# A change to a kernel

A Trainium2 kernel in raw Bass. Each change is traced through the code before it is run; then its result is given, and at the end why.

## The inputs

From the reference program:

~~~python
kernel_name = 'mk_xattn_ffn_d2_seqx_r4_b40b0f'
~~~

The reference program's inputs, by name, type and shape:

~~~text
x: float32 [2, 1024, 256]
ctx_1024: float32 [2, 77, 256]
mask_BxS2_bf1: bool [2, 77]
L0_xattn_Wq: float32 [256, 256]
L0_xattn_bq: float32 [256]
L0_xattn_Wk: float32 [256, 256]
L0_xattn_bk: float32 [256]
L0_xattn_Wv: float32 [256, 256]
L0_xattn_bv: float32 [256]
L0_xattn_Wo: float32 [256, 256]
L0_xattn_bo: float32 [256]
L0_xattn_rk_table: float32 [257, 16]
L0_xattn_rv_table: float32 [257, 16]
L0_ffn_router_weight: float32 [8, 256]
L0_ffn_router_bias: float32 [8]
L0_ffn_gate_up_proj: float32 [8, 256, 1024]
L0_ffn_gate_up_bias: float32 [8, 1024]
L0_ffn_down_proj: float32 [8, 512, 256]
L0_ffn_down_bias: float32 [8, 256]
L1_xattn_ln_x_g: float32 [256]
L1_xattn_ln_x_b: float32 [256]
L1_xattn_ln_l_g: float32 [256]
L1_xattn_ln_l_b: float32 [256]
L1_xattn_qn_g: float32 [64]
L1_xattn_kn_g: float32 [64]
L1_xattn_Wq: float32 [256, 1024]
L1_xattn_Wkv: float32 [256, 2048]
L1_xattn_Wout: float32 [1024, 256]
L1_xattn_bout: float32 [256]
L1_ffn_Wg: float32 [256, 8]
L1_ffn_W1: float32 [8, 256, 1024]
L1_ffn_b1: float32 [8, 1024]
L1_ffn_W2: float32 [8, 1024, 256]
L1_ffn_b2: float32 [8, 256]
~~~

## The kernel

This version passes the check below. Parts that the changes do not touch are left out, as marked.

~~~python
from contextlib import ExitStack, contextmanager
import concourse.bass as bass
from concourse import mybir
import numpy as np
F32 = mybir.dt.float32
F32R = mybir.dt.float32r
BF16 = mybir.dt.bfloat16
I32 = mybir.dt.int32
U32 = mybir.dt.uint32
U8 = mybir.dt.uint8
ALU = mybir.AluOpType
ACT = mybir.ActivationFunctionType
AX = mybir.AxisListType
P = 128
BATCH, SEQ, E = 2, 1024, 256
CTX = 77
TOKENS = BATCH * SEQ
TILES = TOKENS // P
EC = E // P
# ... lines 20 to 33 left out
BANK = 512
# ... lines 35 to 39 left out
H1, D1 = 16, 64
KEYS = SEQ + CTX
KT_TILES = SEQ // P + 1
PAIRS = H1 // 2
# ... lines 44 to 50 left out
        self.engine, self.sem, self.n = engine, sem, 0
# ... lines 52 to 57 left out
def layer_norm(nc, name, src, dst, ident, dstT=None, gain=None, shift=None, store=None):
    with phase(nc) as ctx:
        sb = lambda n, s, d=F32: ctx.enter_context(nc.sbuf_tensor(f"{name}_{n}", s, d))
        sem = lambda n: nc.alloc_semaphore(f"{name}_{n}")
# ... lines 62 to 66 left out
        turned = [ctx.enter_context(nc.psum_tensor(f"{name}_turned{i}", [P, EC, P], F32)) for i in range(4)]
# ... lines 68 to 70 left out
        block = ctx.enter_context(nc.Block())
# ... lines 72 to 92 left out
        def _(pool):
            nc.gpsimd.memset(exponent[:, :], -0.5).then_inc(exponent_set, 1)
            pool.wait_ge(exponent_set, 1)
            for g in range(TILES // LN_GROUP):
                pool.wait_ge(variance_done, g + 1)
                cols = slice(g * LN_GROUP, (g + 1) * LN_GROUP)
                nc.gpsimd.tensor_tensor(rstd[:, cols], variance[:, cols], exponent[:, cols], ALU.pow).then_inc(rstd_done, 1)
        @block.tensor
        def _(pe):
            for t in range(TILES if dstT is not None else 0):
                pe.wait_ge(dst_done, t + 1)
                if t >= 4:
                    pe.wait_ge(copied, t - 3)
                for c in range(EC):
                    ins = nc.tensor.transpose(turned[t % 4][:, c, :], dst[:, t, c * P:(c + 1) * P], ident[:, :])
                ins.then_inc(turned_done, 1)
# ... lines 109 to 121 left out
        def _(sp):
            if store is not None:
                rows, stored = store
                for t in range(TILES):
                    sp.wait_ge(dst_done, t + 1)
                    sp.dma_start(rows[t * P:(t + 1) * P, :], dst[:, t, :]).then_inc(stored, 16)
# ... lines 128 to 130 left out
        block = ctx.enter_context(nc.Block())
        @block.sync
        def _(sp):
            sp.dma_start(xres[:, :, :], x.rearrange("b (t p) e -> p (b t) e", p=P)).then_inc(x_loaded, 16)
            sp.dma_start(ident[:, :], ident_in).then_inc(x_loaded, 16)
            sp.wait_ge(x_loaded, 32)
def layer0_attention(nc, I, xres, ident):
    with phase(nc) as ctx:
        sb = lambda n, s, d=F32: ctx.enter_context(nc.sbuf_tensor(f"a0_{n}", s, d))
        sem = lambda n: nc.alloc_semaphore(f"a0_{n}")
# ... lines 141 to 188 left out
            step, bias_ready, tails = sem2("step"), sem2("bias_ready"), sem2("tails")
# ... lines 190 to 192 left out
            def _(sp):
                sp.wait_ge(tails, 1)
                sp.dma_start(rv[:, :, :, GROUP - 1, 0:D0], I["rel_v"]).then_inc(rv_loaded, 16)
                sp.wait_ge(zeroed, 1)
                for n in range(NN):
                    sp.dma_start(prob_d[n].rearrange("p j h -> p (j h)"), zeros[:, :]).then_inc(cleared, 16)
                sp.wait_ge(cleared, 16 * NN)
                sp.wait_ge(rv_loaded, 16)
            @block.gpsimd
            def _(pool):
                nc.gpsimd.memset(zeros[:, :], 0.0).then_inc(zeroed, 1)
                nc.gpsimd.memset(vpacked[:, :, :, :, :], 0.0)
# ... lines 205 to 223 left out
                            ins = nc.tensor.matmul(pq[i % 4][:, :], W["Wq"][:, c, g * P:(g + 1) * P],
                                                   xnT[:, c, n * BANK:(n + 1) * BANK], start=c == 0, stop=c == EC - 1)
# ... lines 226 to 284 left out
        probT = sb("probT", [P, 2, TURN, P])
        rsum = sb("rsum", [P, H0])
        O = sb("O", [P, H0, D0])
        OT = sb("OT", [P, EC, P])
        yb = sb("yb", [P, E])
        ps = ctx.enter_context(nc.psum_tensor("a0_ps", [P, SB, BANK], F32))
        pt = [ctx.enter_context(nc.psum_tensor(f"a0_pt{i}", [P, TURN, P], F32)) for i in range(2)]
        po = ctx.enter_context(nc.psum_tensor("a0_po", [P, H0, V0], F32))
        py = ctx.enter_context(nc.psum_tensor("a0_py", [P, BANK], F32))
# ... lines 294 to 298 left out
        p_stored, t_done, t_out, pt_used = (sem(n) for n in ("p_stored", "t_done", "t_out", "pt_used"))
        o_out, ot_done, ot_out, y_done, y_out = (sem(n) for n in ("o_out", "ot_done", "ot_out", "y_done", "y_out"))
        step = sem("step")
# ... lines 302 to 328 left out
        block = ctx.enter_context(nc.Block())
# ... lines 330 to 349 left out
        def _(pool):
            for h, key, keys, c, row in PLACES:
                nc.gpsimd.dma_start(vpacked[row:row + keys, c, :, h - first_head[c], :],
                                    vones[key:key + keys, 1, :, h, :]).then_inc(v_placed, 16)
            pool.wait_ge(v_placed, 16 * len(PLACES))
# ... lines 355 to 428 left out
            def project_outputs(i):
                pe.wait_ge(ot_out, i + 1)
                for c in range(EC):
                    ins = nc.tensor.matmul(py[:, E:2 * E], OT[:, c, :], Wo[:, c, :], start=c == 0, stop=c == EC - 1)
                ins.then_inc(y_done, 1)
# ... lines 434 to 514 left out
            def normalise(i):
                dve.wait_ge(pt_used, round_ends[value_order[i]])
                if i:
                    dve.wait_ge(ot_done, i)
                s.after(nc.vector.reciprocal(rsum[:, :], po[:, :, D0]))
                nc.vector.tensor_tensor(O[:, :, :], po[:, :, 0:D0],
                                        rsum[:, :].unsqueeze(2).to_broadcast([P, H0, D0]), ALU.mult).then_inc(o_out, 1)
            def add_outputs(i):
                t = value_order[i]
                dve.wait_ge(y_done, i + 1)
                nc.vector.tensor_tensor(yb[:, :], py[:, E:2 * E], bo[:, :], ALU.add).then_inc(y_out, 1)
                dve.wait_ge(y_out, i + 1)
                s.after(nc.vector.tensor_tensor(xres[:, t, :], xres[:, t, :], yb[:, :], ALU.add))
# ... lines 528 to 539 left out
        sb = lambda n, s, d=F32: ctx.enter_context(nc.sbuf_tensor(f"{name}_{n}", s, d))
        sem = lambda n: nc.alloc_semaphore(f"{name}_{n}")
        Wr, br, iota, lane, before = constants
# ... lines 543 to 552 left out
        first = sb("first", [P, TILES])
# ... lines 554 to 562 left out
        part = sb("part", [P, 2, SLOT_COLS], I32)
# ... lines 564 to 578 left out
        step, shifted, exps = sem("step"), sem("shifted"), sem("exps")
        logits_done, masks_done, counts_done, hot_done, inverse_done = (
            sem(n) for n in ("logits_done", "masks_done", "counts_done", "hot_done", "inverse_done"))
        block = ctx.enter_context(nc.Block())
        @block.sync
        def _(sp):
            refill(sp, logits_done, inverse_done)
# ... lines 586 to 603 left out
        def _(act):
            act.wait_ge(shifted, 2)
            nc.scalar.activation(ex[:, :, :], less[:, :, :], ACT.Exp).then_inc(exps, 1)
            nc.scalar.activation(second[:, :], gap[:, :], ACT.Exp).then_inc(exps, 1)
# ... lines 608 to 702 left out
def experts(nc, name, layer, ident, lists, xn_rows, y_rows, up, down, bup, bdown, weights_ready, ff):
# ... lines 704 to 708 left out
    with phase(nc) as ctx:
        sb = lambda n, s, d=F32: ctx.enter_context(nc.sbuf_tensor(f"{name}_{n}", s, d))
        sem = lambda n: nc.alloc_semaphore(f"{name}_{n}")
        ps = lambda n, s: ctx.enter_context(nc.psum_tensor(f"{name}_{n}", s, F32))
# ... lines 713 to 722 left out
        py = ps("py", [P, BANK])
        gathered = [sem(f"gathered{q}") for q in range(GATHERS)]
        scattered = sem("scattered")
        xT_done, xT_out, h_done, h_out, a_done, aT_done, aT_out, y_done, y_out = (
            sem(n) for n in ("xT_done", "xT_out", "h_done", "h_out", "a_done", "aT_done", "aT_out", "y_done", "y_out"))
        step, gate_ready, sig_ready = sem("step"), sem("gate_ready"), sem("sig_ready")
        block = ctx.enter_context(nc.Block())
# ... lines 730 to 853 left out
def combine(nc, name, gates, y_rows, xres, out=None):
    with phase(nc) as ctx:
        got = [ctx.enter_context(nc.sbuf_tensor(f"{name}_got{i}", [P, TOPK, E], F32)) for i in range(4)]
        loaded = [nc.alloc_semaphore(f"{name}_loaded{i}") for i in range(4)]
        added, half = nc.alloc_semaphore(f"{name}_added"), nc.alloc_semaphore(f"{name}_half")
        stored = nc.alloc_semaphore(f"{name}_stored")
        rows = y_rows[0:DUMP, :].rearrange("(k t p) e -> t p k e", k=TOPK, p=P)
        block = ctx.enter_context(nc.Block())
        @block.sync
        def _(sp):
            for t in range(TILES):
                if t >= 4:
                    sp.wait_ge(added, t - 3)
                sp.dma_start(got[t % 4][:, :, :], rows[t]).then_inc(loaded[t % 4], 16)
        @block.scalar
        def _(act):
            if out is not None:
                tiles = out.rearrange("b (t p) e -> (b t) p e", p=P)
                for t in range(TILES):
                    act.wait_ge(added, t + 1)
                    act.dma_start(tiles[t], xres[:, t, :]).then_inc(stored, 16)
                act.wait_ge(stored, 16 * TILES)
        @block.vector
        def _(dve):
            for t in range(TILES):
                dve.wait_ge(loaded[t % 4], 16 * (t // 4 + 1))
                nc.vector.scalar_tensor_tensor(xres[:, t, :], got[t % 4][:, 0, :], gates[:, 0, t:t + 1], xres[:, t, :],
                                               ALU.mult, ALU.add).then_inc(half, 1)
                dve.wait_ge(half, t + 1)
                nc.vector.scalar_tensor_tensor(xres[:, t, :], got[t % 4][:, 1, :], gates[:, 1, t:t + 1], xres[:, t, :],
                                               ALU.mult, ALU.add).then_inc(added, 1)
def mixture(nc, I, xres, ident, layer, out=None):
# ... lines 886 to 892 left out
    y_rows = nc.dram_tensor(f"{name}_y_rows", [DUMP + BLOCKS * P, E], F32).ap()
    with phase(nc) as ctx:
        gates = ctx.enter_context(nc.sbuf_tensor(f"{name}_gates", [P, TOPK, TILES], F32))
        with ExitStack() as c2:
            sb = lambda n, s, d=F32: c2.enter_context(nc.sbuf_tensor(f"{name}_{n}", s, d))
            sem = lambda n: nc.alloc_semaphore(f"{name}_{n}")
# ... lines 899 to 904 left out
            c3 = c2.enter_context(ExitStack())
            sb3 = lambda n, s, d=F32: c3.enter_context(nc.sbuf_tensor(f"{name}_{n}", s, d))
# ... lines 907 to 909 left out
            before = sb3("before", [P, P])
# ... lines 911 to 943 left out
                    (weights_loaded, 16 * (2 * NE + 2)), ff)
        combine(nc, f"{name}c", gates, y_rows, xres, out)
class Pair:
# ... lines 947 to 979 stand in the diff
        attn = outer.enter_context(ExitStack())
        sb = lambda n, s, d=F32: attn.enter_context(nc.sbuf_tensor(f"a1_{n}", s, d))
        sem = lambda n: nc.alloc_semaphore(f"a1_{n}")
        latT = sb("latT", [P, EC, TOKENS])
        ctxT = sb("ctxT", [P, EC, BATCH * CTX])
        valid = sb("valid", [CTX, BATCH])
        gamma = sb("gamma", [P, 1])
        maskf = sb("maskf", [P, BATCH, CTX])
        with ExitStack() as c2:
            sb2 = lambda n, s, d=F32: c2.enter_context(nc.sbuf_tensor(f"a1n_{n}", s, d))
# ... lines 990 to 1021 left out
                def _(pool):
                    nc.gpsimd.memset(expo[:, :], -0.5).then_inc(expo_set, 1)
                    pool.wait_ge(expo_set, 1)
                    pool.wait_ge(var_done, 1)
                    nc.gpsimd.tensor_tensor(rstd[:, :], var[:, :], expo[:, :], ALU.pow).then_inc(rstd_done, 1)
# ... lines 1027 to 1045 left out
                def _(pe):
                    pe.wait_ge(cn_done, BATCH)
                    for b in range(BATCH):
                        for e in range(EC):
                            ins = nc.tensor.transpose(pc[:, e, b, 0:CTX], cn[:, b, e * P:(e + 1) * P], ident[0:CTX, 0:CTX])
                    ins.then_inc(pc_done, 1)
                @block.scalar
                def _(act):
                    act.wait_ge(loaded, 144)
                    act.wait_ge(pc_done, 1)
                    for e in range(EC):
                        nc.scalar.activation(ctxT[:, e, :].rearrange("p (b k) -> p b k", b=BATCH), pc[:, e, :, 0:CTX],
                                             ACT.Identity, bias=cnb[:, e:e + 1], scale=cng[:, e:e + 1])
            layer_norm(nc, "a1lat", xres, lat, ident)
            layer_norm(nc, "a1ln", lat, lat2, ident, latT, gain=lng, shift=lnb)
            with nc.Block() as block:
                @block.vector
                def _(dve):
# ... lines 1064 to 1066 left out
                    for e in range(EC):
                        x = ctxT[:, e, :].rearrange("p (b k) -> p b k", b=BATCH)
                        y = stand_in[:, e, :].rearrange("p (b k) -> p b k", b=BATCH)
                        first = latT[:, e, :].rearrange("p (b s) -> p b s", b=BATCH)[:, :, 0:1].to_broadcast([P, BATCH, CTX])
                        s.mark(v.tensor_tensor(x, x, maskf[:, :, :], ALU.mult))
                        s.after(v.tensor_tensor(y, first, maskn[:, :, :], ALU.mult))
                        s.after(v.tensor_tensor(x, x, y, ALU.add))
        W2 = KEYS + 1
# ... lines 1075 to 1081 stand in the diff
        kvar, qvar = sb("kvar", [P, KT_TILES * 2]), sb("qvar", [P, S * 2])
        kinv, qinv = sb("kinv", [P, KT_TILES * 2]), sb("qinv", [P, S * 2])
        expo = sb("expo", [P, KT_TILES * 2])
        one = sb("one", [P, 1])
        kdup = sb("kdup", [P, KT_TILES, 2, 2, D1])
        qdup = sb("qdup", [P, S, 2, 2, D1])
# ... lines 1088 to 1160 stand in the diff
                    half, folds = sq.rearrange("p t (h d) -> p (t h) d", h=2), FOLDS
                    for k in range(folds):
                        w = D1 >> (k + 1)
                        g_.tensor_tensor(half[:, :, 0:w], half[:, :, 0:w], half[:, :, w:2 * w], ALU.add).then_inc(summed, 1)
# ... lines 1165 to 1171 left out
                    for h in range(2):
                        src = nat[:, :, h * D1:(h + 1) * D1]
                        scale = inv[:, :].rearrange("p (t h) -> p t h", h=2)[:, :, h:h + 1].to_broadcast([P, tiles, D1])
# ... lines 1175 to 1177 left out
                for k, step in enumerate(QUERY_TURNS):
                    lo = BANK if step.endswith("b") else 0
                    pool.wait_ge(act_freed, count(pair, step, COPIED))
                    q = QHL[:, pair.parity, int(step[1]), lo:lo + BANK]
                    g_.tensor_tensor(q, qgam[:, k % 2, :], one[:, :].to_broadcast([P, BANK]), ALU.mult).then_inc(qhigh, 1)
                    pool.wait_ge(qhigh, n * 4 + (k + 1))
# ... lines 1184 to 1189 stand in the diff
                    body(Pair(i * 2 + r, 0, 0, r), False)
        @block.tensor
        def _(pe):
            t_ = nc.tensor
            def project(out, x, i, parity):
                for c in range(EC):
                    ins = t_.matmul(out, x[:, c, :], W[:, parity, i, c, :], start=c == 0, stop=c == EC - 1)
                return ins
            def piece(pair, step):
                k = PIECES.index(step)
                if k or not (isinstance(pair.g, int) and pair.g == 0):
                    before = PIECES[k - 1]
                    owner = pair if k else Pair(pair.g - 1, 0, 0, 0)
                    if before in COPIED:
                        pe.wait_ge(act_freed, count(owner, before, COPIED))
# ... lines 1205 to 1211 stand in the diff
                if step == "c":
                    project(side[0:CTX, 0:P], ctx, 1, par)
                    ins = project(side[0:CTX, P:2 * P], ctx, 2, par)
                elif len(step) == 2 and step != "Kc":
# ... lines 1216 to 1244 left out
            def turn(pair, u):
                out = slot[u % 2]
                pe.wait_ge(exped, pair.g * UNITS + (u + 1))
                for j in range(S):
                    ins = t_.transpose(out[:, j * P:(j + 1) * P], prob[:, u % 2, j * P:(j + 1) * P], ident[:, :])
                    if j == HALF - 1:
                        ins.then_inc(turned, 1)
# ... lines 1252 to 1309 stand in the diff
                    if first:
                        act.wait_ge(set_up, NSET)
                    else:
                        act.wait_ge(scaled, pair.g * 2 - (1 if step == "Ka" else 0))
                if step in QUERY_TURNS:
                    k = QUERY_TURNS.index(step)
# ... lines 1316 to 1329 stand in the diff
                else:
                    a_.activation(KHL[:, pair.parity, int(step[1]), 0, lo * P:lo * P + BANK], side[:, :], ACT.Copy).then_inc(high, 1)
            def exponentials(pair, u):
                act.wait_ge(peaked, pair.g * UNITS + (u + 1))
# ... lines 1334 to 1356 stand in the diff
                    nxt = ahead(pair, u, 1)
                    if nxt[0]:
# ... lines 1359 to 1378 stand in the diff
                        v.memset(KHL[:, p, h, part, KEYS:W2].bitcast(F32), 0.0).then_inc(padded, 1)
            for i in range(2):
                v.memset(slot[i][:, 2 * BANK:], 0.0).then_inc(padded, 1)
            def peak(pair, u):
                n = (pair.g * UNITS + u) * 3
                part = part_peak[:, u % 2, :]
# ... lines 1385 to 1387 left out
                dve.wait_ge(part_peaked, (pair.g * UNITS + u) * 2 + 2)
                v.tensor_reduce(npeak[:, u % 2:u % 2 + 1], part, AX.X, ALU.max, negate=True).then_inc(peaked, 1)
            def piece(pair, step):
                lo = HALF if step.endswith("b") else 0
                if step in SPLIT:
                    dve.wait_ge(high, count(pair, step, SPLIT))
# ... lines 1394 to 1407 stand in the diff
                    ins.then_inc(dve_freed, 1)
            def bound(pair, step):
                if step in ("Qb", "K0b"):
                    j = int(step == "K0b")
                    var = (kvar, qvar)[j]
# ... lines 1413 to 1461 stand in the diff
                    if nxt[0]:
                        peak(*nxt)
# ... lines 1464 to 1530 stand in the diff
    mixture(nc, I, xres, ident, 1, out)
PHASES = [layer0_attention, layer0_mixture, layer1_attention, layer1_mixture]
def lay_out(inputs):
    a = {n: np.asarray(v) for n, v in inputs.items()}
# ... lines 1535 to 1543 left out
    rows = np.clip(np.arange(BAND)[None, :] - (P - 1) - P * np.arange(NEAR)[:, None], -REACH, REACH) + REACH
# ... lines 1545 to 1558 left out
        out[f"L1_xattn_{n}"] = a[f"L1_xattn_{n}"].reshape(EC, P).T
    for n in ("qn_g", "kn_g"):
        out[f"L1_xattn_{n}"] = np.tile(a[f"L1_xattn_{n}"], 2)[:, None]
# ... lines 1562 to 1569 stand in the diff
    with ExitStack() as ctx:
        xres = ctx.enter_context(nc.sbuf_tensor("xres", [P, TILES, E], F32))
        ident = ctx.enter_context(nc.sbuf_tensor("ident", [P, P], F32))
# ... lines 1573 to 1588 left out
~~~

## The check

Each version is built for the chip and then run in the instruction-level simulator with its race detector on. The run must end, and the outputs must be finite and agree with the reference within bounds. A version can fail by a data race, a semaphore race, a deadlock, NaN or inf, wrong values, a read of memory that it has not written, or a refusal by the build. The simulator fills memory that was never written with NaN and refuses most reads of bytes that still belong to an earlier tile.

## Change 1, to the kernel above

~~~diff
--- before.py
+++ after.py
@@ -947,33 +947,39 @@
     def __init__(self, g, b, hp, parity):
         self.g, self.b, self.hp, self.parity = g, b, hp, parity
     def previous(self):
+        if isinstance(self.g, int):
+            return Pair(self.g - 1, *divmod(self.g - 1, PAIRS), 1 - self.parity) if self.g else None
         return Pair(self.g - 1, self.b, self.hp - 1, 1 - self.parity)
     def next(self):
         if isinstance(self.g, int):
             return Pair(self.g + 1, *divmod(self.g + 1, PAIRS), 1 - self.parity) if self.g + 1 < BATCH * PAIRS else None
         return Pair(self.g + 1, self.b, self.hp + 1, 1 - self.parity)
 UNITS = 2 * (SEQ // P)
-GROUPS = UNITS // 2
+GROUPS = UNITS // 4
 def tile_head(u):
     return u // 4 * 2 + u % 2, u // 2 % 2
+PARTS = [[8, 0], [1, 2], [3, 4], [5, 6, 7]]
 PIECES = ["Ka", "Kb", "c", "Qa", "Qb", "Va", "Vb", "K0a", "K0b", "K1a", "K1b", "Kc", "Q0a", "Q1a", "Q0b", "Q1b"]
 QUERY_TURNS = ["Q0a", "Q1a", "Q0b", "Q1b"]
-COPIED = ["Ka", "Kb", "Qa", "Qb"] + QUERY_TURNS
+COPIED = ["Ka", "Kb", "c", "Qa", "Qb", "Va", "Vb"] + QUERY_TURNS
 SPLIT = [p for p in PIECES if p not in COPIED]
 def count(pair, step, steps):
     return pair.g * len(steps) + (steps.index(step) + 1)
 def ahead(pair, u, by):
     return (pair, u + by) if u + by < UNITS else (pair.next(), u + by - UNITS)
+def group_before(pair, u, by):
+    gi = u // 4 - by
+    return (pair, gi) if gi >= 0 else (pair.previous(), gi + GROUPS)
 def all_pairs(engine, body):
     for b in range(BATCH):
+        first, last = b * PAIRS, (b + 1) * PAIRS - 1
+        body(Pair(first, b, 0, 0))
         with engine.Fori(0, PAIRS // 2 - 1) as i:
-            for r in range(2):
-                body(Pair(i * 2 + (b * PAIRS + r), b, i * 2 + r, r))
-        for hp in (PAIRS - 2, PAIRS - 1):
-            body(Pair(b * PAIRS + hp, b, hp, hp % 2))
+            for r in (1, 2):
+                body(Pair(i * 2 + (first + r), b, i * 2 + r, r % 2))
+        body(Pair(last, b, PAIRS - 1, (PAIRS - 1) % 2))
 def layer1_attention(nc, I, xres, ident):
     with phase(nc) as outer:
-        o_rows = nc.dram_tensor("a1_o_rows", [TOKENS, H1 * D1], F32).ap()
         OC = H1 * D1 // P
         Wout, bout = (outer.enter_context(nc.sbuf_tensor(f"a1o_{n}", s, F32)) for n, s in (("Wout", [P, OC, E]), ("bout", [P, E])))
         w_out_loaded = nc.alloc_semaphore("a1o_w_out_loaded")
@@ -1075,7 +1081,7 @@
         S = SEQ // P
         KHL = sb("KHL", [P, 2, 2, 2, W2], F32R)
         QHL = sb("QHL", [P, 2, 2, SEQ], F32R)
-        VHL = sb("VHL", [P, 2, KT_TILES, 2, 2, D1], F32R)
+        V = sb("V", [P, 2, KT_TILES, 2, D1])
         W = sb("W", [P, 2, 3, EC, P])
         knat, qnat = sb("knat", [P, KT_TILES, P]), sb("qnat", [P, S, P])
         square = sb("square", [P, KT_TILES, P])
@@ -1088,73 +1094,59 @@
         qgam = sb("qgam", [P, 2, BANK])
         npeak = sb("npeak", [P, 2])
         prob = sb("prob", [P, 2, KEYS])
-        probT = sb("probT", [P, 2, 2, KT_TILES, 2, P], F32R)
+        probT = sb("probT", [P, 2, KT_TILES, 2, 2 * P])
         part_peak = sb("part_peak", [P, 2, 2])
         latent_sum = sb("latent_sum", [P, 2])
         masked = sb("masked", [P, CTX])
-        rsum = sb("rsum", [P, 4, 2])
-        fold = sb("fold", [P, D1])
+        rsum = sb("rsum", [P, 2, 2, 2])
+        rwide = sb("rwide", [P, 2, 2, D1])
+        rT = sb("rT", [P, 2 * P])
         OT = sb("OT", [P, 2 * P])
-        O = sb("O", [P, 2, S, P])
         slot = [attn.enter_context(nc.psum_tensor(f"a1_slot{i}", [P, 3 * BANK], F32)) for i in range(2)]
         side = attn.enter_context(nc.psum_tensor("a1_side", [P, BANK], F32))
         po = attn.enter_context(nc.psum_tensor("a1_po", [P, BANK], F32))
-        po_t, po_n = po[:, 0:2 * P], po[:, 2 * P:2 * P + 2 * D1]
+        po_t = po[:, 0:2 * P]
         filled, act_freed, dve_freed = sem("filled"), sem("act_freed"), sem("dve_freed")
         set_up, padded, squared, bounded, powered, scaled, summed = (
             sem(n) for n in ("set_up", "padded", "squared", "bounded", "powered", "scaled", "summed"))
         high, qhigh, qlow, bank_filled, part_peaked, peaked = (
             sem(n) for n in ("high", "qhigh", "qlow", "bank_filled", "part_peaked", "peaked"))
-        exped, turned, probT_high, probT_low, row_summed, weighed, OT_out, folded, rsum_done, o_out = (
-            sem(n) for n in ("exped", "turned", "probT_high", "probT_low", "row_summed", "weighed", "OT_out", "folded",
-                             "rsum_done", "o_out"))
-        o_stored = [sem(f"o_stored{i}") for i in range(2)]
+        exped, turned, probT_act, probT_dve, row_summed, inverted, widened, r_turned, r_out = (
+            sem(n) for n in ("exped", "turned", "probT_act", "probT_dve", "row_summed", "inverted", "widened", "r_turned", "r_out"))
+        weighed, normalised, y_done, added, based = (sem(n) for n in ("weighed", "normalised", "y_done", "added", "based"))
         w_loaded = [sem(f"w_loaded{i}") for i in range(2)]
-        NSET = 9
+        NSET = 3
         FOLDS = D1.bit_length() - 1
         HALF = S // 2
         block = attn.enter_context(nc.Block())
         @block.sync
         def _(sp):
-            def load_weights(b_hp, parity):
-                for i, (name, off) in enumerate((("Wq", 0), ("Wkv", 0), ("Wkv", H1 * D1))):
-                    src = I[f"L1_xattn_{name}"].rearrange("(c p) n -> p c n", p=P)
-                    sp.dma_start(W[:, parity, i, :, :], src[:, :, bass.ds(b_hp * P + off, P)]).then_inc(w_loaded[parity], 16)
+            def load_weights(hp, parity):
+                sp.dma_start(W[:, parity].rearrange("p i c n -> p (i c n)"),
+                             I["L1_xattn_Wpair"][bass.ds(hp, 1)].rearrange("a p i c n -> p (a i c n)")
+                             ).then_inc(w_loaded[parity], 16)
             for i in range(2):
-                sp.sem_inc(o_stored[i], 16)
                 load_weights(i, i)
             def body(pair):
                 if not isinstance(pair.g, int) or pair.g + 2 < BATCH * PAIRS:
                     sp.wait_ge(filled, count(pair, PIECES[-1], PIECES))
                     load_weights((pair.hp + 2) % PAIRS if isinstance(pair.g, int) else pair.hp + 2, pair.parity)
-                sp.wait_ge(o_out, pair.g * GROUPS + (GROUPS + 2))
-                rows = o_rows[pair.b * SEQ:(pair.b + 1) * SEQ, :].rearrange("(t p) n -> p t n", p=P)
-                hp = pair.hp
-                cols = bass.ds(hp * P, P)
-                sp.dma_start(rows[:, :, cols], O[:, pair.parity, :, :]).then_inc(o_stored[pair.parity], 16)
             all_pairs(sp, body)
-            for i in range(2):
-                sp.wait_ge(o_stored[i], 16 * BATCH * PAIRS // 2 + 16)
+            sp.wait_ge(w_loaded[0], 16 * (BATCH * PAIRS // 2 + 1))
+            sp.wait_ge(w_loaded[1], 16 * (BATCH * PAIRS // 2))
         @block.gpsimd
         def _(pool):
             g_ = nc.gpsimd
             g_.memset(expo[:, :], -0.5).then_inc(set_up, 1)
             g_.memset(one[:, :], 1.0).then_inc(set_up, 1)
             g_.memset(knat[:, KT_TILES - 1, :], 0.0).then_inc(set_up, 1)
-            g_.memset(VHL[:, 1].bitcast(F32), 0.0).then_inc(set_up, 1)
-            g_.memset(probT[:, 1].bitcast(F32), 0.0).then_inc(set_up, 1)
-            g_.memset(rsum[:, :, :], 1.0).then_inc(set_up, 1)
-            g_.memset(OT[:, :], 0.0).then_inc(set_up, 1)
             pool.wait_ge(set_up, NSET)
             def body(pair, first):
                 n = pair.g
                 for j, (nat, dup, var, inv, step, last) in enumerate(((knat, kdup, kvar, kinv, "c", "Kc"),
                                                                       (qnat, qdup, qvar, qinv, "Qb", "Q1b"))):
                     tiles = nat.shape[1]
-                    if j == 0:
-                        pool.wait_ge(high, count(pair, step, SPLIT))
-                    else:
-                        pool.wait_ge(act_freed, count(pair, step, COPIED))
+                    pool.wait_ge(act_freed, count(pair, step, COPIED))
                     sq = square[:, 0:tiles, :]
                     g_.tensor_tensor(sq, nat[:, :, :], nat[:, :, :], ALU.mult).then_inc(squared, 1)
                     pool.wait_ge(squared, n * 2 + (j + 1))
@@ -1184,6 +1176,9 @@
                     g_.tensor_tensor(q[D1:, :], qgam[D1:, k % 2, :], q[D1:, :], ALU.subtract).then_inc(qlow, 1)
                     pool.wait_ge(qlow, n * 4 + (k + 1))
             body(Pair(0, 0, 0, 0), True)
+            pool.wait_ge(w_out_loaded, 32)
+            g_.tensor_tensor(xres[:, :, :], xres[:, :, :], bout[:, :].unsqueeze(1).to_broadcast([P, TILES, E]),
+                             ALU.add).then_inc(based, 1)
             body(Pair(1, 0, 0, 1), False)
             with pool.Fori(1, BATCH * PAIRS // 2) as i:
                 for r in range(2):
@@ -1205,7 +1200,7 @@
                     else:
                         pe.wait_ge(dve_freed, count(owner, before, SPLIT))
                 if k == 0:
-                    pe.wait_ge(w_loaded[pair.parity], (pair.g - pair.parity) * 24 + 48)
+                    pe.wait_ge(w_loaded[pair.parity], (pair.g - pair.parity) * 8 + 16)
                 b, par = pair.b, pair.parity
                 ctx = ctxT[:, :, b * CTX:(b + 1) * CTX]
                 lo = HALF if step.endswith("b") else 0
@@ -1252,58 +1247,91 @@
                 t_.transpose(out[0:CTX, SEQ:SEQ + P], prob[:, u % 2, SEQ:KEYS], ident[:, :]).then_inc(turned, 1)
             def weigh(pair, gi, part):
                 if part == 0:
-                    pe.wait_ge(probT_low, (pair.g * GROUPS + gi) * 4 + 5)
-                    pe.wait_ge(o_out, pair.g * GROUPS + (gi + 2))
+                    pe.wait_ge(probT_act, pair.g * UNITS + (gi + 1) * 4)
+                    pe.wait_ge(probT_dve, pair.g * UNITS + (gi + 1) * 4)
+                    if gi or not (isinstance(pair.g, int) and pair.g == 0):
+                        pe.wait_ge(normalised, pair.g * GROUPS + gi)
                     if gi == 0:
-                        pe.wait_ge(dve_freed, count(pair, "Vb", SPLIT))
-                for j in range(KT_TILES):
+                        pe.wait_ge(act_freed, count(pair, "Vb", COPIED))
+                for j in PARTS[part]:
                     rows = P if j < S else CTX
-                    ins = t_.matmul(po_t, VHL[0:rows, pair.parity, j, gi % 2, :, :].rearrange("p a d -> p (a d)"),
-                                    probT[0:rows, gi % 2, part, j, :, :].rearrange("p t q -> p (t q)"),
-                                    start=part == 0 and j == 0, stop=part == 1 and j == S)
-                if part == 1:
+                    for h in range(2):
+                        ins = t_.matmul(po_t[h * D1:(h + 1) * D1, :], V[0:rows, pair.parity, j, h, :], probT[0:rows, gi % 2, j, h, :],
+                                        start=j == PARTS[0][0], stop=j == PARTS[-1][-1])
+                if part == len(PARTS) - 1:
                     ins.then_inc(weighed, 1)
-            def fold_outputs(pair, gi):
-                pe.wait_ge(OT_out, pair.g * GROUPS + (gi + 3))
-                for i in range(2):
-                    ins = t_.matmul(po_n[:, i * D1:(i + 1) * D1], OT[:, i * P:(i + 1) * P], fold[:, :], start=True, stop=True)
-                ins.then_inc(folded, 1)
+            def turn_sums(pair, gi):
+                pe.wait_ge(widened, pair.g * GROUPS + (gi + 1))
+                for t in range(2):
+                    ins = t_.transpose(side[:, t * P:(t + 1) * P],
+                                       rwide[:, t, :, :].rearrange("p h d -> p (h d)"), ident[:, :])
+                ins.then_inc(r_turned, 1)
+            def project_outputs(pair, gi):
+                pe.wait_ge(normalised, pair.g * GROUPS + (gi + 1))
+                for t in range(2):
+                    ins = t_.matmul(side[:, t * E:(t + 1) * E], OT[:, t * P:(t + 1) * P],
+                                    Wout[:, bass.ds(pair.hp, 1), :].rearrange("p a n -> p (a n)"), start=True, stop=True)
+                ins.then_inc(y_done, 1)
             start = Pair(0, 0, 0, 0)
             for step in PIECES:
                 piece(start, step)
             pe.wait_ge(padded, 10)
             score(start, 0)
             score(start, 1)
-            pe.wait_ge(set_up, NSET)
+            pe.wait_ge(w_out_loaded, 32)
             def body(pair):
-                after, before = pair.next(), pair.previous()
+                after = pair.next()
                 for u in range(UNITS):
+                    one_before, two_before = group_before(pair, u, 1), group_before(pair, u, 2)
                     turn(pair, u)
-                    if u % 2 == 0:
-                        fold_outputs(*(pair, u // 2 - 2) if u >= 4 else (before, u // 2 - 2 + GROUPS))
+                    if u % 4 == 1 and two_before[0]:
+                        owner, gi = two_before
+                        if after:
+                            pe.wait_ge(act_freed if PIECES[u - 1] in COPIED else dve_freed,
+                                       count(after, PIECES[u - 1], COPIED if PIECES[u - 1] in COPIED else SPLIT))
+                        else:
+                            pe.wait_ge(r_out, owner.g * GROUPS + (gi + 1))
+                        project_outputs(owner, gi)
+                    if u % 4 == 2 and one_before[0]:
+                        owner, gi = one_before
+                        if after:
+                            pe.wait_ge(act_freed if PIECES[u - 1] in COPIED else dve_freed,
+                                       count(after, PIECES[u - 1], COPIED if PIECES[u - 1] in COPIED else SPLIT))
+                        elif two_before[0]:
+                            pe.wait_ge(added, owner.g * GROUPS + gi)
+                        turn_sums(owner, gi)
+                    if one_before[0]:
+                        weigh(*one_before, u % 4)
                     if after:
+                        if u % 4 == 1 and two_before[0]:
+                            pe.wait_ge(added, two_before[0].g * GROUPS + (two_before[1] + 1))
+                        if u % 4 == 2 and one_before[0]:
+                            pe.wait_ge(r_out, one_before[0].g * GROUPS + (one_before[1] + 1))
                         piece(after, PIECES[u])
-                    weigh(*(pair, u // 2 - 1) if u >= 2 else (before, GROUPS - 1), u % 2)
                     nxt = ahead(pair, u, 2)
                     if nxt[0]:
-                        pe.wait_ge(probT_low, (pair.g * UNITS + u) * 2 + 3)
+                        pe.wait_ge(probT_act, pair.g * UNITS + (u + 1))
+                        pe.wait_ge(probT_dve, pair.g * UNITS + (u + 1))
                         score(*nxt)
             all_pairs(pe, body)
             last = Pair(BATCH * PAIRS - 1, BATCH - 1, PAIRS - 1, (PAIRS - 1) % 2)
-            fold_outputs(last, GROUPS - 2)
-            for part in range(2):
+            pe.wait_ge(r_out, BATCH * PAIRS * GROUPS - 1)
+            project_outputs(last, GROUPS - 2)
+            pe.wait_ge(added, BATCH * PAIRS * GROUPS - 1)
+            turn_sums(last, GROUPS - 1)
+            for part in range(len(PARTS)):
                 weigh(last, GROUPS - 1, part)
-            fold_outputs(last, GROUPS - 1)
+            pe.wait_ge(r_out, BATCH * PAIRS * GROUPS)
+            project_outputs(last, GROUPS - 1)
         @block.scalar
         def _(act):
             a_ = nc.scalar
-            act.sem_inc(OT_out, 1)
             def piece(pair, step):
                 act.wait_ge(filled, count(pair, step, PIECES))
                 first = isinstance(pair.g, int) and pair.g == 0
                 lo = HALF if step.endswith("b") else 0
                 half = side[:, :].rearrange("p (t h d) -> p t h d", h=2, d=D1)
-                V = VHL[:, pair.parity]
+                Vp = V[:, pair.parity]
                 K = knat[:, :, :].rearrange("p t (h d) -> p t h d", h=2)
                 Q = qnat[:, :, :].rearrange("p t (h d) -> p t h d", h=2)
                 if step in ("Ka", "Qa"):
@@ -1316,14 +1344,14 @@
                     if k >= 2 or not first:
                         act.wait_ge(qlow, count(pair, step, QUERY_TURNS) - 2)
                     a_.activation(qgam[:, k % 2, :], side[:, :], ACT.Copy, scale=gamma[:, 0:1]).then_inc(act_freed, 1)
-                elif step in COPIED:
+                elif step in ("Ka", "Kb", "Qa", "Qb"):
                     a_.activation((K if step[0] == "K" else Q)[:, lo:lo + HALF], half, ACT.Copy).then_inc(act_freed, 1)
                 elif step == "c":
                     a_.activation(K[0:CTX, S], half[0:CTX, 0], ACT.Copy)
-                    a_.activation(V[0:CTX, S, :, 0], half[0:CTX, 1], ACT.Identity,
-                                  scale=valid[:, pair.b:pair.b + 1]).then_inc(high, 1)
+                    a_.activation(Vp[0:CTX, S], half[0:CTX, 1], ACT.Identity,
+                                  scale=valid[:, pair.b:pair.b + 1]).then_inc(act_freed, 1)
                 elif step[0] == "V":
-                    a_.activation(V[:, lo:lo + HALF, :, 0], half, ACT.Copy).then_inc(high, 1)
+                    a_.activation(Vp[:, lo:lo + HALF], half, ACT.Copy).then_inc(act_freed, 1)
                 elif step == "Kc":
                     a_.activation(KHL[:, pair.parity, :, 0, SEQ:KEYS], side[:, 0:2 * CTX].rearrange("p (h k) -> p h k", h=2),
                                   ACT.Copy).then_inc(high, 1)
@@ -1334,23 +1362,25 @@
                 bias = npeak[:, u % 2:u % 2 + 1]
                 a_.activation(prob[:, u % 2, 0:SEQ], slot[u % 2][:, 0:SEQ], ACT.Exp, bias=bias, accum_out=latent_sum[:, u % 2:u % 2 + 1])
                 a_.activation(prob[:, u % 2, SEQ:KEYS], slot[u % 2][:, SEQ:KEYS], ACT.Exp, bias=bias).then_inc(exped, 1)
-            def copy_high(pair, u):
-                n = (pair.g * UNITS + u) * 2
-                for i, (lo, hi) in enumerate(((0, HALF), (HALF, KT_TILES))):
-                    act.wait_ge(turned, n + (i + 1))
-                    a_.activation(probT[:, u // 2 % 2, 0, lo:hi, u % 2, :], slot[u % 2][:, lo * P:hi * P].rearrange("p (t q) -> p t q", q=P),
-                                  ACT.Copy).then_inc(probT_high, 1)
-            def copy_outputs(pair, gi):
-                act.wait_ge(weighed, pair.g * GROUPS + (gi + 2))
-                a_.activation(OT[:, :], po_t, ACT.Copy).then_inc(OT_out, 1)
+            def copy_first(pair, u):
+                act.wait_ge(turned, (pair.g * UNITS + u) * 2 + 1)
+                t, h = tile_head(u)
+                a_.activation(probT[:, u // 4 % 2, 0:HALF, h, u % 2 * P:(u % 2 + 1) * P],
+                              slot[u % 2][:, 0:HALF * P].rearrange("p (t q) -> p t q", q=P), ACT.Copy).then_inc(probT_act, 1)
+            def copy_sums(pair, gi):
+                act.wait_ge(r_turned, pair.g * GROUPS + (gi + 1))
+                a_.activation(rT[:, :], side[:, 0:2 * P], ACT.Copy).then_inc(r_out, 1)
             start = Pair(0, 0, 0, 0)
             for step in PIECES:
                 piece(start, step)
             exponentials(start, 0)
             def body(pair):
-                after, before = pair.next(), pair.previous()
+                after = pair.next()
                 for u in range(UNITS):
-                    copy_high(pair, u)
+                    one_before = group_before(pair, u, 1)
+                    copy_first(pair, u)
+                    if u % 4 == 2 and one_before[0]:
+                        copy_sums(*one_before)
                     early = after and PIECES[u] in ("K0a", "K0b", "Kc", "K1a", "K1b")
                     if early:
                         piece(after, PIECES[u])
@@ -1359,20 +1389,11 @@
                         exponentials(*nxt)
                     if after and not early:
                         piece(after, PIECES[u])
-                    if u % 2:
-                        copy_outputs(*(pair, u // 2 - 1) if u >= 2 else (before, GROUPS - 1))
             all_pairs(act, body)
-            copy_outputs(Pair(BATCH * PAIRS - 1, 0, 0, 0), GROUPS - 1)
+            copy_sums(Pair(BATCH * PAIRS - 1, 0, 0, 0), GROUPS - 1)
         @block.vector
         def _(dve):
             v = nc.vector
-            dve.sem_inc(probT_low, 1)
-            dve.sem_inc(rsum_done, 1)
-            dve.sem_inc(row_summed, 5)
-            for h in range(2):
-                rows = slice(h * D1, (h + 1) * D1)
-                v.tensor_copy(fold[rows, :], ident[rows, rows]).then_inc(set_up, 1)
-            dve.wait_ge(set_up, NSET)
             for p in range(2):
                 for h in range(2):
                     for part in range(2):
@@ -1394,14 +1415,6 @@
                     if step == "Kc":
                         K, src = KHL[:, pair.parity, :, :, SEQ:KEYS], side[:, 0:2 * CTX].rearrange("p (h k) -> p h k", h=2)
                         ins = v.tensor_tensor(K[:, :, 1], src, K[:, :, 0], ALU.subtract)
-                    elif step == "c":
-                        V = VHL[0:CTX, pair.parity, S]
-                        src = side[0:CTX, P:2 * P].rearrange("p (h d) -> p h d", h=2)
-                        ins = v.scalar_tensor_tensor(V[:, :, 1], src, valid[:, pair.b:pair.b + 1], V[:, :, 0], ALU.mult, ALU.subtract)
-                    elif step[0] == "V":
-                        V = VHL[:, pair.parity, lo:lo + HALF]
-                        src = side[:, :].rearrange("p (t h d) -> p t h d", h=2, d=D1)
-                        ins = v.tensor_tensor(V[:, :, :, 1], src, V[:, :, :, 0], ALU.subtract)
                     else:
                         K = KHL[:, pair.parity, int(step[1]), :, lo * P:lo * P + BANK]
                         ins = v.tensor_tensor(K[:, 1], side[:, :], K[:, 0], ALU.subtract)
@@ -1413,49 +1426,53 @@
                     dve.wait_ge(summed, pair.g * (2 * FOLDS) + (j + 1) * FOLDS)
                     sums = square[:, 0:(KT_TILES, S)[j], :].rearrange("p t (h d) -> p (t h) d", h=2)
                     v.tensor_scalar(var[:, :], sums[:, :, 0], D1 * 1e-16, None, ALU.max).then_inc(bounded, 1)
+            def copy_rest(pair, u):
+                dve.wait_ge(turned, (pair.g * UNITS + u) * 2 + 2)
+                t, h = tile_head(u)
+                v.tensor_copy(probT[:, u // 4 % 2, HALF:KT_TILES, h, u % 2 * P:(u % 2 + 1) * P],
+                              slot[u % 2][:, HALF * P:KT_TILES * P].rearrange("p (t q) -> p t q", q=P)).then_inc(probT_dve, 1)
             def row_sum(pair, u):
-                n = pair.g * UNITS + u
-                dve.wait_ge(exped, n + 1)
-                dve.wait_ge(row_summed, n + 5)
+                dve.wait_ge(exped, pair.g * UNITS + (u + 1))
+                if u or not (isinstance(pair.g, int) and pair.g == 0):
+                    dve.wait_ge(row_summed, pair.g * UNITS + u)
+                t, h = tile_head(u)
                 v.tensor_tensor_reduce(masked[:, :], prob[:, u % 2, SEQ:KEYS], maskf[:, pair.b, :], 1.0,
                                        latent_sum[:, u % 2:u % 2 + 1], ALU.mult, ALU.add,
-                                       accum_out=rsum[:, u // 2 % 4, u % 2:u % 2 + 1]).then_inc(row_summed, 1)
-            def copy_low(pair, u, i):
-                lo, hi = ((0, HALF), (HALF, KT_TILES))[i]
-                dve.wait_ge(probT_high, (pair.g * UNITS + u) * 2 + (i + 1))
-                pT = probT[:, u // 2 % 2, :, lo:hi, u % 2, :]
-                v.tensor_tensor(pT[:, 1], slot[u % 2][:, lo * P:hi * P].rearrange("p (t q) -> p t q", q=P), pT[:, 0],
-                                ALU.subtract).then_inc(probT_low, 1)
+                                       accum_out=rsum[:, u // 4 % 2, u % 2, h:h + 1]).then_inc(row_summed, 1)
             def invert(pair, gi):
-                r = rsum[:, gi % 4, :]
-                dve.wait_ge(row_summed, (pair.g * GROUPS + gi) * 2 + 7)
-                v.reciprocal(r, r).then_inc(rsum_done, 1)
+                r = rsum[:, gi % 2, :, :]
+                dve.wait_ge(row_summed, (pair.g * GROUPS + (gi + 1)) * 4)
+                v.reciprocal(r, r).then_inc(inverted, 1)
+                dve.wait_ge(inverted, pair.g * GROUPS + (gi + 1))
+                v.tensor_copy(rwide[:, :, :, :], r.unsqueeze(3).to_broadcast([P, 2, 2, D1])).then_inc(widened, 1)
             def normalise(pair, gi):
-                n = pair.g * GROUPS + (gi + 3)
-                r = rsum[:, gi % 4, :]
-                dve.wait_ge(rsum_done, n)
-                dve.wait_ge(folded, n)
-                if gi == 0:
-                    dve.wait_ge(o_stored[pair.parity], (pair.g - pair.parity) * 8 + 16)
-                t, h = tile_head(2 * gi)
-                v.tensor_tensor(O[:, pair.parity, t:t + 2, h * D1:(h + 1) * D1], po_n.rearrange("p (t d) -> p t d", t=2),
-                                r.unsqueeze(2).to_broadcast([P, 2, D1]), ALU.mult).then_inc(o_out, 1)
+                dve.wait_ge(r_out, pair.g * GROUPS + (gi + 1))
+                dve.wait_ge(weighed, pair.g * GROUPS + (gi + 1))
+                v.tensor_tensor(OT[:, :], po_t, rT[:, :], ALU.mult).then_inc(normalised, 1)
+            def add_outputs(pair, gi):
+                dve.wait_ge(y_done, pair.g * GROUPS + (gi + 1))
+                tile = pair.b * S + 2 * gi
+                x = xres[:, tile:tile + 2, :].rearrange("p t e -> p (t e)")
+                v.tensor_tensor(x, x, side[:, :], ALU.add).then_inc(added, 1)
             start = Pair(0, 0, 0, 0)
             for step in PIECES:
                 piece(start, step)
                 bound(start, step)
             peak(start, 0)
             peak(start, 1)
+            dve.wait_ge(based, 1)
             def body(pair):
-                after, before = pair.next(), pair.previous()
+                after = pair.next()
                 for u in range(UNITS):
-                    if u % 2 == 0:
-                        normalise(*(pair, u // 2 - 2) if u >= 4 else (before, u // 2 - 2 + GROUPS))
-                    copy_low(pair, u, 0)
-                    copy_low(pair, u, 1)
+                    two_before = group_before(pair, u, 2)
+                    if u % 4 == 0 and two_before[0]:
+                        normalise(*two_before)
+                    copy_rest(pair, u)
+                    if u % 4 == 1 and two_before[0]:
+                        add_outputs(*two_before)
                     row_sum(pair, u)
-                    if u % 2:
-                        invert(*(pair, u // 2 - 1) if u >= 2 else (before, GROUPS - 1))
+                    if u % 4 == 3:
+                        invert(pair, u // 4)
                     if after:
                         piece(after, PIECES[u])
                     nxt = ahead(pair, u, 2)
@@ -1464,67 +1481,12 @@
                     if after:
                         bound(after, PIECES[u])
             all_pairs(dve, body)
-            last = Pair(BATCH * PAIRS - 1, 0, 0, (PAIRS - 1) % 2)
-            invert(last, GROUPS - 1)
-            normalise(last, GROUPS - 2)
-            normalise(last, GROUPS - 1)
+            last = Pair(BATCH * PAIRS - 1, BATCH - 1, PAIRS - 1, (PAIRS - 1) % 2)
+            for gi in (GROUPS - 2, GROUPS - 1):
+                normalise(last, gi)
+                add_outputs(last, gi)
+            dve.wait_ge(added, BATCH * PAIRS * GROUPS)
         attn.close()
-        with ExitStack() as c3:
-            sb3 = lambda n, s, d=F32: c3.enter_context(nc.sbuf_tensor(f"a1o_{n}", s, d))
-            sem3 = lambda n: nc.alloc_semaphore(f"a1o_{n}")
-            o = sb3("o", [P, 4, H1 * D1])
-            oT = sb3("oT", [P, 2, OC, P])
-            yb = sb3("yb", [P, 2, E])
-            pT = [c3.enter_context(nc.psum_tensor(f"a1o_pT{i}", [P, OC, P], F32)) for i in range(2)]
-            py = [c3.enter_context(nc.psum_tensor(f"a1o_py{i}", [P, BANK], F32)) for i in range(2)]
-            t_done, t_out, y_done, y_out, added = (sem3(n) for n in ("t_done", "t_out", "y_done", "y_out", "added"))
-            o_loaded = [sem3(f"o_loaded{i}") for i in range(4)]
-            with nc.Block() as block:
-                @block.sync
-                def _(sp):
-                    for t in range(TILES):
-                        if t >= 4:
-                            sp.wait_ge(t_done, t - 3)
-                        sp.dma_start(o[:, t % 4, :], o_rows[t * P:(t + 1) * P, :]).then_inc(o_loaded[t % 4], 16)
-                @block.tensor
-                def _(pe):
-                    def project(t):
-                        pe.wait_ge(t_out, t + 1)
-                        if t >= 2:
-                            pe.wait_ge(y_out, t - 1)
-                        for c in range(OC):
-                            ins = nc.tensor.matmul(py[t % 2][:, 0:E], oT[:, t % 2, c, :], Wout[:, c, :],
-                                                   start=c == 0, stop=c == OC - 1)
-                        ins.then_inc(y_done, 1)
-                    pe.wait_ge(w_out_loaded, 32)
-                    for t in range(TILES):
-                        pe.wait_ge(o_loaded[t % 4], 16 * (t // 4 + 1))
-                        if t >= 2:
-                            pe.wait_ge(t_out, t - 1)
-                        for c in range(OC):
-                            ins = nc.tensor.transpose(pT[t % 2][:, c, :], o[:, t % 4, c * P:(c + 1) * P], ident[:, :])
-                        ins.then_inc(t_done, 1)
-                        if t:
-                            project(t - 1)
-                    project(TILES - 1)
-                @block.scalar
-                def _(act):
-                    for t in range(TILES):
-                        act.wait_ge(t_done, t + 1)
-                        if t >= 2:
-                            act.wait_ge(y_done, t - 1)
-                        nc.scalar.activation(oT[:, t % 2, :, :], pT[t % 2][:, :, :], ACT.Copy).then_inc(t_out, 1)
-                @block.vector
-                def _(dve):
-                    dve.wait_ge(w_out_loaded, 32)
-                    for t in range(TILES):
-                        dve.wait_ge(y_done, t + 1)
-                        if t >= 2:
-                            dve.wait_ge(added, t - 1)
-                        nc.vector.tensor_tensor(yb[:, t % 2, :], py[t % 2][:, 0:E], bout[:, :], ALU.add).then_inc(y_out, 1)
-                        dve.wait_ge(y_out, t + 1)
-                        nc.vector.tensor_tensor(xres[:, t, :], xres[:, t, :], yb[:, t % 2, :], ALU.add).then_inc(added, 1)
-                    dve.wait_ge(added, TILES)
 def layer0_mixture(nc, I, xres, ident):
     mixture(nc, I, xres, ident, 0)
 def layer1_mixture(nc, I, xres, ident, out=None):
@@ -1562,8 +1524,10 @@
     out["mask"] = a["mask_BxS2_bf1"].reshape(1, -1).view(np.uint8)
     out["maskT"] = a["mask_BxS2_bf1"].T.view(np.uint8)
     out["ctx"] = a["ctx_1024"]
-    for n in ("Wq", "Wkv", "Wout"):
-        out[f"L1_xattn_{n}"] = a[f"L1_xattn_{n}"]
+    wq, wkv = (a[f"L1_xattn_{n}"].reshape(EC, P, -1, P) for n in ("Wq", "Wkv"))
+    by_pair = np.stack([wq, wkv[:, :, :PAIRS], wkv[:, :, PAIRS:]]).transpose(3, 2, 0, 1, 4)
+    out["L1_xattn_Wpair"] = by_pair[[p % PAIRS for p in range(PAIRS + 1)]]
+    out["L1_xattn_Wout"] = a["L1_xattn_Wout"]
     out["L1_xattn_bout"] = a["L1_xattn_bout"][None, :]
     return {n: np.ascontiguousarray(v) for n, v in out.items()}
 def program(nc, I, out):
~~~

### Trace

1. The diff in order.
 - Helpers: integer `previous`, `GROUPS = 4`, `PARTS`, `COPIED` gains c/Va/Vb, `group_before`, and `all_pairs` peels the first and last pair.
 - Buffers: `VHL` becomes `V`, `probT` is reshaped, `rwide`/`rT` are new, `O`/`fold` are gone. New semaphores, `NSET = 3`.
 - SP: one weight DMA per pair from `L1_xattn_Wpair`.
 - Pool: memsets removed, `xres += bout` added.
 - PE: `weigh` in four parts, `turn_sums`, `project_outputs` on `side`.
 - ACT: `copy_first`, `copy_sums`. DVE: `copy_rest`, `invert`, `normalise`, `add_outputs`.
 - Final projection block removed; `lay_out` builds `Wpair`.

2. Loop indices. PAIRS = 8. For b=0: pair 0, then i=0..2 with r=1,2 gives hp 1..6, parity `r % 2`, then pair 7, parity 1. `next` of 7 is Pair(8,1,0,0); `previous` of 8 is Pair(7,0,7,1). A loop pair's neighbours stay within hp 0..7 of its batch. Indices agree.

3. Does the weight load go out of bounds or miscount? A loop pair always loads `hp + 2`; hp 6 asks for row 8. `by_pair[[p % PAIRS for p in range(PAIRS + 1)]]` has 9 rows, row 8 being pair 0. The transpose gives (8, P, 3, EC, P), matching `W[:, parity]`. Parity 0 loads once at the start and at g=0,2,..,14: 9, and SP waits 16*9. Parity 1: one plus g=1,..,13, 8, and 16*8 is waited. PE waits (g-parity)*8+16: 16 at g=0, 32 at g=2. Each reload follows `filled` of the pair that read those weights, so two loads never share a semaphore in flight. Closed.

4. Setup counts. `expo`, `one` and the `knat` tail give 3 = NSET; the removed DVE increments go with the removed `fold`. `padded` is 8 + 2 = 10 as waited. Removed zeroing of `V` and `probT`: `weigh` reads `V[0:rows...]` and `probT[0:rows...]` with 77 rows at j=8, so unwritten V rows are never read. `copy_rest` reads slot columns up to 1152 on all partitions; `v.memset(slot[i][:, 2 * BANK:], 0.0)` wrote that bank first. `rsum`, `OT` and `rT` are each written before read.

5. Layout. `tile_head(u)` over 4G..4G+3 gives tiles 2gi, 2gi+1 and both heads. `probT[..., h, u%2*P...]` holds tile by 128 columns. Matmul output `po_t[h*D1:(h+1)*D1, :]` is [64,256], start partition 0 or 64. Both heads open a group in one bank; the Trainium skill's PSUM page says the `first_mm` clear covers only the quadrants written, and groups in different quadrants are independent. `start` is j==8, `stop` j==7: `PARTS` lists every j once. `rwide[t, (h d)]` transposed puts 1/sum on the same (h d, t q) places as `po_t`. `Wout[:, hp, :]` contracts over h*64+d, as the removed code did with c = hp. Tile `b*S + 2*gi` comes from the owner's b, so g=8 working on pair 7 writes batch 0. Operands in PSUM are one per DVE instruction.

6. `side`, shared by pieces, sums and projections; G is the absolute group. At u%4==1 PE waits the freed count of `PIECES[u-1]` (Ka, Qb, K0b, Q0a at u=1,5,9,13), projects G-2, waits `added`, then writes its piece. At u%4==2 it waits the piece of u-1, transposes sums of G-1, waits `r_out`, then writes its piece. COPIED and SPLIT counts follow the order of PIECES. Closed while `after` exists.

7. Pair 15 has no `after`. At u=1 PE waits only `r_out` of (14,2), but Q0b and Q1b were put in `side` later. Can project overwrite Q1b while ACT reads it? ACT runs `piece(after, "Q1b")` at pair 14 u=15, then at pair 15 u=0 `exponentials(pair, 1)`. PE's `turn(15, 1)` first waits `exped` = 242, posted by that exponential. The Trainium skill states ACT's queue is strict FIFO, and the Exp's increment comes after the copy on that queue. At u=2 `added` ≥ G-1 covers the projection of G-2; at u=5 `r_out` covers the sums. Closed.

8. Single buffers.
 - `po`: weigh(G-1) part 0 waits `normalised` ≥ G-1.
 - `OT`: normalise(G-2) waits `weighed` ≥ G-1, incremented by PE after project(G-3).
 - `rT`: copy_sums(G-1) waits `r_turned`, after PE's wait on normalise(G-2).
 - `rwide`: invert(G) follows `copy_rest` at u=3, whose `turned` PE posts after turn_sums(G-1).
 - `probT` slot: copies at group G+2 wait a `turned` later than weigh(G). The skill says MATMULs complete in program order.
 - `slot`: score of u+2 waits both `probT_act` and `probT_dve` ≥ u+1. ACT reads bank 0, DVE banks 1 and 2, so no collision.

9. `V` by parity: pair g+1 shares a slot with g-1, whose group 3 is weighed during pair g, u=0..3. Piece c at u=2 rewrites tile 8. Part 0 is [8, 0] at u=0, so tile 8 is read before c is filled; Va at u=5 follows part 3 at u=3. Closed by `PARTS`.

10. Deadlock run. Pair 0: group 0 weighed at u=4..7, sums turned at u=6 (widened by DVE at u=3), copied by ACT at u=6; DVE normalise at u=8 needs `r_out` 1 and `weighed` 1, both available. PE at u=8 waits `normalised` 1, u=9 projects, DVE adds after copy_rest(9), which needs only turn(9). ACT's early K1a at u=9 waits for PE past that add; the add does not need ACT's next exponential. Middle windows repeat. Tail: project 62, `added` 63, turn_sums 63, weigh 63, `r_out` 64, project 63; DVE does normalise/add 62 then 63; ACT copies sums 63. No cycle.

11. `xres`: Pool adds bout after `w_out_loaded` 32; DVE waits `based` before any add, after finishing what Pool's first body needs. Repeated adds to one tile are separated by PE's wait on `added` and DVE's later waits on PE. The end waits `added` 64.

12. Space: V saves 9216 bytes per partition, `probT` stays 36864, `O` saves 8192, the new tiles take about 2 KiB. PSUM stays at eight banks.

13. No fault found. The riskiest access is the projection into `side` in pair 15 with no piece wait, closed by `pe.wait_ge(exped, pair.g * UNITS + (u + 1))` in `turn`. Score lines are left out. The forecast is a pass.

Verdict before the run: it passes the check (chance of passing: 84 in 100).

### Result

The version passed the check. It also gave the right result on a Trainium2 chip.

## Why change 1 passed

A near version failed with a data race:

~~~text
RaceCondition: Single-core race (core 0)
WRITE(a1_masked) without proper synchronization with prior op WRITE(a1_masked) which is DVE instruction #2618, but this WRITE is only synchronized with DVE instructions through #2616.
Prior Instruction I-14864 : DVE TENSOR_TENSOR_REDUCE wait:S[a1_exped]>=255 out=[dt.float32@a1_masked_set:[[77, 128], [1, 77]], dt.float32@a1_rsum_set+5:[[8, 128], [1, 1]]] in=[dt.float32@a1_prob_set+1024:[[2202, 128], [1, 77]], dt.float32@a1_maskf_set+77:[[154, 128], [1, 77]], dt.float32@a1_latent_sum_set:[[2, 128], [1, 1]], 1] isa_opcode=174 verify=True op_name=TENSOR_TENSOR_REDUCE rd1_en=True subdim=0 shape=CustomDveShape.TTSS imm2=0.0 row=1 perf_max=0 stateful=False 
[cut]
~~~

From that version to this one:

~~~diff
--- before.py
+++ after.py
@@ -1133,4 +1133,6 @@
                     load_weights((pair.hp + 2) % PAIRS if isinstance(pair.g, int) else pair.hp + 2, pair.parity)
             all_pairs(sp, body)
+            sp.wait_ge(w_loaded[0], 16 * (BATCH * PAIRS // 2 + 1))
+            sp.wait_ge(w_loaded[1], 16 * (BATCH * PAIRS // 2))
         @block.gpsimd
         def _(pool):
@@ -1432,4 +1434,6 @@
             def row_sum(pair, u):
                 dve.wait_ge(exped, pair.g * UNITS + (u + 1))
+                if u or not (isinstance(pair.g, int) and pair.g == 0):
+                    dve.wait_ge(row_summed, pair.g * UNITS + u)
                 t, h = tile_head(u)
                 v.tensor_tensor_reduce(masked[:, :], prob[:, u % 2, SEQ:KEYS], maskf[:, pair.b, :], 1.0,
~~~

The easy place to break is the single scratch tile `masked`, which every `row_sum` on DVE writes. `dve.wait_ge(row_summed, pair.g * UNITS + u)` holds each write until the previous one has completed; it takes over from the removed `dve.wait_ge(row_summed, n + 5)`.

The near version lacks that wait. Its message names the earlier write: `a1_exped` >=255 is 15*16 + 14 + 1, so pair 15, u=14. `a1_rsum_set+5` agrees: slot 14//4%2 = 1, u%2 = 0, h = 1, giving 4 + 0 + 1. The unsynchronised writer is likely the `row_sum` of u=15.

Elsewhere DVE meets a wait on a later increment of its own between two row sums, such as `part_peaked` in `peak(*nxt)`. At u=14 of the last pair `ahead(pair, u, 2)` gives no pair, `after` is none, and `invert` runs only at u%4 == 3. The wait `copy_rest` makes on `turned` follows PE, which does not depend on that row sum. With the added line u=15 waits for 255.

The rule behind the message: two DVE writes to the same bytes need a wait or an explicit drain between them. The VectorE page likewise says issue order does not make a same-engine read-after-write safe. No printed line reads `masked`, so damage on a chip from the near version is doubtful and not run.

The trace in hindsight. The forecast was right. Steps 7 to 9 carry the verdict: `exped` 242, the single buffers and `PARTS` recount correctly, as do the 9 and 8 weight loads of step 3.

The gap is step 8: its "Single buffers" are `po`, `OT`, `rT`, `rwide`, `probT` and `slot`. `masked`, the tile the near version raced on, and the replaced `row_summed` wait appear in no step, so the pass was forecast without closing that risk. Step 13 chose the `side` projection as riskiest; its `exped` wait does hold.

The use of `slot` in step 8 rests partly on score lines left out. The pass settles, for the simulator, the doubts about `side` in pair 15 and the tail order.

To carry over. When a change rewrites the semaphore counts of a pipelined DVE loop, check each scratch output written on every trip, `accum_out` companions included, for a wait on the previous write, above all in the last trips where the next unit's work and its waits drop out.
